# A change to a kernel

A Trainium2 kernel in raw Bass. Each change is traced through the code before it is run; then its result is given, and at the end why.

## The inputs

From the reference program:

~~~python
kernel_name = 'mk_prb_d2_jaxref_r4_c7d531'
~~~

The reference program's inputs, by name, type and shape:

~~~text
L0_attn_hidden_states: float32 [4, 1024, 256]
L0_attn_alpha: float32 [1, 1, 256]
L0_attn_fc_w: float32 [256, 256]
L0_attn_fc_b: float32 [256]
L0_attn_fc_r_w: float32 [256, 256]
L0_attn_fc_r_b: float32 [256]
L0_attn_fc_i_w: float32 [256, 256]
L0_attn_fc_i_b: float32 [256]
L0_attn_fc_gate_w: float32 [256, 256]
L0_attn_fc_gate_b: float32 [256]
L0_attn_norm_w: float32 [256]
L0_attn_norm2_w: float32 [256]
L0_attn_mlp_gate_w: float32 [768, 256]
L0_attn_mlp_gate_b: float32 [768]
L0_attn_mlp_fc_w: float32 [768, 256]
L0_attn_mlp_fc_b: float32 [768]
L0_attn_out_w: float32 [256, 768]
L0_attn_out_b: float32 [256]
L0_ffn_fast_b: float32 [16, 16]
L0_ffn_w_fc: float32 [1024, 256]
L0_ffn_w_proj: float32 [256, 1024]
L0_ffn_u: float32 [1024, 16]
L0_ffn_v: float32 [16, 256]
L0_ffn_gate: float32 []
L1_attn_norm_w: float32 [256]
L1_attn_skip_w: float32 [512, 256]
L1_attn_in_w: float32 [512, 256]
L1_attn_conv_w: float32 [512, 4]
L1_attn_conv_b: float32 [512]
L1_attn_wd1: float32 [64, 512]
L1_attn_wd2: float32 [512, 64]
L1_attn_wd2_b: float32 [512]
L1_attn_wB: float32 [16, 512]
L1_attn_wC: float32 [16, 512]
L1_attn_A_log: float32 [512, 16]
L1_attn_W_D: float32 [512]
L1_attn_out_w: float32 [256, 512]
L1_ffn_gate_w: float32 [256, 8]
L1_ffn_gate_b: float32 [8]
L1_ffn_w1: float32 [8, 256, 2048]
L1_ffn_b1: float32 [8, 2048]
L1_ffn_w2: float32 [8, 1024, 256]
L1_ffn_b2: float32 [8, 256]
~~~

## The kernel

This version passes the check below. Parts that the changes do not touch are left out, as marked.

~~~python
import math
from contextlib import ExitStack
import concourse.bass as bass
from concourse import mybir
P = 128
F32 = mybir.dt.float32
F32R = mybir.dt.float32r
BF16 = mybir.dt.bfloat16
I32 = mybir.dt.int32
U32 = mybir.dt.uint32
ALU = mybir.AluOpType
ACT = mybir.ActivationFunctionType
AX_X = mybir.AxisListType.X
NTOK = 4096
SEQ = 1024
D = 256
KD = D // P
T = 512
NCH = NTOK // T
# ... lines 20 to 24 left out
KH = HID // P
# ... lines 26 to 29 left out
BANKS = 8
# ... lines 31 to 42 left out
NE = 8
TOPK = 2
FF = 1024
KF = FF // P
NJ = NTOK // P
NPICK = TOPK * NJ
S = 256
NT = (NTOK * TOPK + NE * (S - 1)) // S
assert NT % 2 == 1
NSLOT = NT * S
TMAX = NTOK // S
# ... lines 54 to 58 left out
    first, n = {}, 1
    for name, times in steps:
        first[name] = n
# ... lines 62 to 69 left out
def layer0(nc, dram):
# ... lines 71 to 87 left out
    with ExitStack() as ctx:
        def sb(name, shape, dt=F32):
            return ctx.enter_context(nc.sbuf_tensor(name, shape, dt))
        def sem(name):
            return ctx.enter_context(nc.semaphore(name))
        bank = [ctx.enter_context(nc.psum_tensor(f"bank{i}", [P, T], F32)) for i in range(BANKS)]
# ... lines 94 to 104 left out
        brow = sb("brow", [P, D])
# ... lines 106 to 117 left out
        sp = sb("sp", [P, 3, KD])
# ... lines 119 to 146 left out
        spare = sb("spare", [P, T])
# ... lines 148 to 163 left out
        carry = sb("carry", [P, KD])
        keep = sb("keep", [P, 1])
        filled = [sem(f"filled{i}") for i in range(BANKS)]
        drained = [sem(f"drained{i}") for i in range(BANKS)]
# ... lines 168 to 174 left out
        s_zero, zero_out = sem("s_zero"), sem("zero_out")
# ... lines 176 to 182 left out
        s_ln = sem("s_ln")
# ... lines 184 to 187 left out
        s_scan = sem("s_scan")
        s_carry = sem("s_carry")
# ... lines 190 to 199 left out
        def wait_filled(eng, g, c):
            b, i = place[g]
            eng.wait_ge(filled[b], c * uses[b] + (uses[b] + i + 1))
        def wait_drained(eng, g, c):
            b, i = place[g]
            eng.wait_ge(drained[b], c * uses[b] + (uses[b] + i + 1))
# ... lines 206 to 372 left out
            def decay(c):
                for k in range(KD):
                    wait_drained(act, f"R{k}", c)
                    if k == 0:
                        act.wait_ge(s_scan, (c + 1) * KD + KD)
                    act.activation(aT[:, k], rT[:, k], ACT.Exp, scale=ca[:, k:k + 1]).then_inc(s_a, 1)
# ... lines 379 to 674 left out
        def _(pe):
# ... lines 676 to 702 left out
            def turn(g, src, k, c):
# ... lines 704 to 707 left out
            def mean_columns():
                wait_drained(pe, "R1", -1)
                pe.wait_ge(s_prepd, PREPD["half_f"] + 1)
                for m in range(KH):
                    at = m % (KH // 2) * P
                    last = mm(bank[0][:, m:m + 1], half_f[:, m // (KH // 2), at:at + P], ident[:, 0:1], start=True, stop=True)
                last.then_inc(p_prep, 1)
            def spread():
                pe.wait_ge(s_prepd, PREPD["scale_col"] + 1)
                for m in range(KH):
                    at = m % (KH // 2) * P
                    if m % (KH // 2) == 0:
                        wait_drained(pe, f"I{m // (KH // 2)}", -1)
                    last = mm(bank[1 + m // (KH // 2)][0:LR, at:at + P], scale_col[:, 1, m:m + 1].to_broadcast([P, LR]),
                              ident[:], start=True, stop=True)
                last.then_inc(p_prep, 1)
# ... lines 724 to 880 left out
E_IN = 512
KE = E_IN // P
NST = 16
DR = 64
TAPS = 4
PAD = TAPS - 1
# ... lines 887 to 889 left out
for _name, _n in (("norm_w", KD), ("conv_w", KE * TAPS), ("conv_b", KE), ("dt_b", KE), ("A_log", KE * NST),
                  ("W_D", KE)):
    V1[_name] = _at
    _at += _n
# ... lines 894 to 914 stand in the diff
        else:
            p = q + 1
        return p if 0 <= p < NCH else None
    slots = [(-2, n) for n in range(24, NU)] + [(q, n) for q in range(-1, NCH) for n in range(NU)]
    order = [(ahead[n], chunk_of(ahead[n], q)) for q, n in slots if n in ahead and chunk_of(ahead[n], q) is not None]
    order += [(g, NCH - 1) for g in ("T2", "T3", "O0", "O1")]
    turn = {key: k for k, key in enumerate(order)}
    bT = nc.dram_tensor("scratch_bT", (NCH, NST, T), F32, kind="Internal").ap()
    with ExitStack() as ctx:
        def sb(name, shape, dt=F32):
            return ctx.enter_context(nc.sbuf_tensor("m_" + name, shape, dt))
        def sem(name):
            return ctx.enter_context(nc.semaphore("m_" + name))
        y = ctx.enter_context(nc.psum_tensor("m_y", [P, SUB, HALF * P], F32))
        da = [ctx.enter_context(nc.psum_tensor(f"m_da{i}", [P, HALF, T], F32)) for i in range(NA)]
        cb = ctx.enter_context(nc.psum_tensor("m_cb", [P, T], F32))
        rb = ctx.enter_context(nc.psum_tensor("m_rb", [P, T], F32))
        dram["held"] = ExitStack()
        first = dram["held"].enter_context(nc.sbuf_tensor("m_first", [P, KE * (PAD + 2 * T) + 2 * KD * E_IN], F32))
        w_first = dram["held"].enter_context(nc.semaphore("m_w_first"))
        dram["first"], dram["w_first"] = first, w_first
        xpad = first[:, 0:KE * (PAD + 2 * T)].rearrange("p (e t) -> p e t", e=KE)
        w_si = first[:, KE * (PAD + 2 * T):].rearrange("p (k n) -> p k n", k=KD)
# ... lines 938 to 940 left out
        w_dt = sb("w_dt", [DR, E_IN])
# ... lines 942 to 946 left out
        xr = sb("xr", [P, KD, T])
        xres = xr[:].rearrange("p k t -> p (k t)").rearrange("p (s d) -> p s d", d=D)
        spare = sb("spare", [P, 4, KE, T])
        cv, ez, w, lw = spare[:, 1], spare[:, 1], spare[:, 2], spare[:, 3]
        y1 = spare[:, 0]
# ... lines 952 to 958 stand in the diff
        dr = drb[0:DR]
        brow = drb[DR:DR + 2 * NST]
        bc3 = [sb(f"bc3{h}", [3 * 2 * NST, T], BF16) for h in range(2)]
        bc2 = spare[DR:DR + 2 * NST, 1, KE - 2].bitcast(BF16)[:, 0:T]
        diag = sb("diag", [P, KE, P])
        taps = sb("taps", [P, KE * TAPS, P])
        dec0 = sb("dec0", [P, KE // HALF, NST])
        bb = sb("bb", [P, 2, NG, T])
# ... lines 967 to 973 stand in the diff
        carry = sb("carry", [P, NST, KE])
        plan = hc.rearrange("p a b t -> p (a b t)")
        used = [0]
        def part(shape, dt=F32):
            n = math.prod(shape[1:])
            at = used[0]
# ... lines 980 to 987 left out
        pick, oh, wts, ex = part([P, TOPK, NJ]), part([P, NPICK, NE]), part([P, TOPK, NJ]), part([P, 3, NJ])
        upper, ones, io_e, io_m, io_t = part([P, P]), part([P, P]), part([P, NE]), part([P, TMAX]), part([1, NT])
        tot, incl, cmp = part([P, NE, NPICK]), part([P, NE, NPICK]), part([P, NE, TMAX])
        nt, tend, base, dstf = part([P, NE]), part([P, NE]), part([P, NE]), part([P, NPICK])
        before, cmpt, texf, tex = part([P, NPICK, NE]), part([1, NT, NE]), part([1, NT]), part([1, NT], I32)
        ext = part([P, NJ, EXT])
        onesrow = ones[:, 0:NPICK]
        ps_before, ps_total = (y[:].rearrange("p s n -> p (s n)")[:, k * T:(k + 1) * T] for k in range(2))
        res_in = sem("res_in")
        vec_in, w_si_in = sem("vec_in"), sem("w_si_in")
        lg_in, s_c0, s_d, s_ex, s_mm, s_out = sem("lg_in"), sem("c0"), sem("d"), sem("ex"), sem("mm"), sem("plan_out")
        w_in, xr_in, mo_out, b_out = sem("w_in"), sem("xr_in"), sem("mo_out"), sem("b_out")
        b_in = [sem(f"b_in{i}") for i in range(2)]
# ... lines 1001 to 1014 stand in the diff
            eng.wait_ge(drained, turn[g, p] + 1)
        def conv_w(e, k):
            at = V1["conv_w"] + e * TAPS + k
            return vec[:, at:at + 1]
        def column(name, e):
            return vec[:, V1[name] + e:V1[name] + e + 1]
        def region(p, e):
            at = PAD + (p % 2) * T
            return xpad[:, e, at:at + T]
# ... lines 1024 to 1027 left out
        def _(sp):
            sp.dma_start(lg, dram["logits"]).then_inc(lg_in, 16)
            sp.dma_start(vec[:], dram["vec1"]).then_inc(vec_in, 16)
            sp.dma_start(w_si, dram["w_si"]).then_inc(w_si_in, 16)
            sp.dma_start(xr[:], dram["xrT"][0:P]).then_inc(xr_in, 16)
            for tile, src in w_loads:
                sp.dma_start(tile, src).then_inc(w_in, 16)
            def load_rows(j):
                if j >= NJ:
                    return
                if j >= 2:
                    sp.wait_ge(picks_out[j % 2], 16 * TOPK * (j // 2))
# ... lines 1040 to 1051 stand in the diff
                sp.wait_ge(s_row, p + 1)
                sp.dma_start(bT[p], brow[0:NST]).then_inc(b_out, 16)
            def load_b(G):
                p, j = G // 8, G % 4
                if p >= NCH:
                    return
                if G % 8 == 0:
                    sp.wait_ge(b_out, 16 * (p + 1))
                if G >= 2:
                    sp.wait_ge(s_bx, (G - 1) * NG)
                src = bT[p:p + 1, j * NG:(j + 1) * NG, :].to_broadcast([P, NG, T])
                sp.dma_start(bb[:, G % 2], src).then_inc(b_in[G % 2], 16)
            def store_rows(p, j):
                wait_drained(sp, f"O{j}", p)
                at = T + p * T + 2 * j * P
                sp.dma_start(dram["mo"][at:at + 2 * P, :].rearrange("(s p) d -> p s d", p=P), mo[:]).then_inc(mo_out, 16)
            sp.wait_ge(s_d, D_STEPS)
            sp.dma_start(dram["ext"], ext).then_inc(s_out, 16)
            sp.dma_start(dram["tex"], tex).then_inc(s_out, 16)
            sp.wait_ge(s_out, 32)
# ... lines 1072 to 1107 stand in the diff
                load_b(8 * q + 9)
                more_rows(32 * q + 24)
            wait_filled(sp, "CV3", NCH - 1)
            sp.wait_ge(tex0_in, 16)
            e = sp.value_load(tex0[0:1, 0:1], min_val=0, max_val=NE - 1)
            sp.dma_start(first[:, 0:2 * KD * FF].rearrange("p (k n) -> p k n", k=KD),
# ... lines 1114 to 1118 left out
            at = T + NTOK - T
            sp.dma_start(dram["mo"][at:at + 2 * P, :].rearrange("(s p) d -> p s d", p=P), mo[:]).then_inc(mo_out, 16)
            wait_drained(sp, "O1", NCH - 1)
            at = T + NTOK - 2 * P
# ... lines 1123 to 1125 left out
        def _(pool):
# ... lines 1127 to 1135 left out
            pool.affine_select(out=upper, in_=ones, compare_op=ALU.is_gt, fill=0.0, base=0, pattern=[[1, P]],
                               channel_multiplier=-1).then_inc(s_c0, 1)
            pool.iota(io_e, pattern=[[1, NE]], base=0, channel_multiplier=0,
                      allow_small_or_imprecise_dtypes=True).then_inc(s_c0, 1)
            pool.iota(io_m, pattern=[[S, TMAX]], base=0, channel_multiplier=0,
                      allow_small_or_imprecise_dtypes=True).then_inc(s_c0, 1)
            pool.iota(ext[:, :, 0].bitcast(I32), pattern=[[P, NJ]], base=T, channel_multiplier=1).then_inc(s_c0, 1)
            pool.iota(io_t, pattern=[[1, NT]], base=0, channel_multiplier=0,
                      allow_small_or_imprecise_dtypes=True).then_inc(s_c0, 1)
# ... lines 1145 to 1158 stand in the diff
                if n == 2 and q >= 1:
                    times_x(q, 1)
                if p >= NCH or p < 0:
                    return
                if n == 16:
                    pool.wait_ge(s_row, p + 1)
                    pool.wait_ge(s_hi, p + 1)
                    alone(q, n)
                    pool.tensor_tensor(bcr, brow, bc3[p % 2][DR:DR + 2 * NST], ALU.subtract).then_inc(s_res, 1)
                    pool.wait_ge(s_res, p + 1)
                if n == 19:
                    pool.wait_ge(s_mid, 2 * p + 2)
                    alone(q, n)
                    pool.tensor_tensor(bc3[p % 2][0:2 * NST], bcr, bc2, ALU.subtract).then_inc(s_low, 1)
                    pool.wait_ge(s_low, p + 1)
                if p == 0:
                    return
                if n in (24, 29):
                    j = (n - 24) // 5
                    cols = slice(HALF * j, HALF * (j + 1))
                    pool.wait_ge(s_wm, 4 * p + 2 * j + 2)
                    pool.tensor_tensor(w[:, cols], ez[:, cols], w[:, cols], ALU.subtract).then_inc(s_c, 1)
                if n in (26, 30):
# ... lines 1182 to 1188 stand in the diff
                    cols = slice(HALF * j, HALF * (j + 1))
                    pool.wait_ge(s_lw, 2 * p + j + 1)
                    pool.tensor_tensor(dl[p % 2][:, cols], lw[:, cols], dl[p % 2][:, cols], ALU.add).then_inc(s_dl, 1)
                if n == 28:
                    times_x(p, 0)
            def inputs(u):
# ... lines 1195 to 1197 left out
                if n % NG == 0:
                    G = u // NG
                    pool.wait_ge(b_in[G % 2], 16 * (G // 2 + 1))
                if u >= NB:
                    pool.wait_ge(s_scan, u - NB + 1)
# ... lines 1203 to 1210 stand in the diff
                    pool.wait_ge(rows_in[j % 2], 32 * (j // 2 + 1))
                at = k * NJ + j
                pool.indirect_dma_start(dram["rec"][:, :], bass.IndirectOffsetOnAxis(ap=dst[:, at:at + 1], axis=0),
                                        rows[:, j % 2, :], None).then_inc(picks_out[j % 2], 16)
            pool.wait_ge(s_d, D_STEPS)
            for a in range(PRE):
                spread_rows(a)
            for u in range(AHEAD):
                inputs(u)
# ... lines 1220 to 1227 stand in the diff
        @block.scalar
        def _(act):
            act.wait_ge(vec_in, 16)
            act.activation(A[:], vec[:, V1["A_log"]:V1["A_log"] + KE * NST], ACT.Exp).then_inc(s_prep, 1)
            act.wait_ge(s_id, 2)
            for e in range(KE):
                for k in range(TAPS):
                    act.activation(taps[:, e * TAPS + k], ident[:], ACT.Copy, scale=conv_w(e, k)).then_inc(s_diag, 1)
            for e in range(KE):
# ... lines 1237 to 1253 stand in the diff
            def silu(p):
                wait_drained(act, "CV3", p)
# ... lines 1256 to 1267 stand in the diff
                act.activation(bc3[p % 2][DR:DR + 2 * NST, :], rb[DR:DR + 2 * NST], ACT.Copy).then_inc(s_hi, 1)
                act.activation(dr, rb[0:DR], ACT.Copy).then_inc(drained, 1)
            def take_rest(p):
                act.wait_ge(s_res, p + 1)
                act.activation(bc2, bcr, ACT.Copy).then_inc(s_mid, 1)
                act.wait_ge(s_mid, 2 * p + 1)
                act.activation(bc3[p % 2][2 * NST:4 * NST, :], bc2, ACT.Copy).then_inc(s_mid, 1)
# ... lines 1275 to 1287 left out
            def extra(q, n):
                p = q + 1
                g = ahead.get(n - 1)
                own = None if g is None else chunk_of(g, q)
                if own is not None:
                    if g[:2] == "IN":
                        take_in(own, int(g[2:]))
                    elif g[:2] == "CV":
                        take_conv(own, int(g[2:]))
                    elif g[:2] == "SK":
                        take_skip(own, int(g[2:]))
                    elif g == "BD":
                        take_rows(own)
                    elif g[:2] == "DT":
                        take_step(own, int(g[2:]))
                    elif g[0] == "T":
# ... lines 1304 to 1311 stand in the diff
                    if n in (20, 24):
                        half = (n - 20) // 4
                        wait_drained(act, f"DT{2 * half + 1}", p)
                        both = ez[:, HALF * half:HALF * (half + 1)]
                        act.activation(both, both, ACT.Exp, scale=-1.0).then_inc(s_ez, 1)
                    if n == 24:
                        act.wait_ge(s_ez, 2 * p + 2)
                        act.activation(lw, ez, ACT.Ln, bias=1.0).then_inc(s_ln, 1)
                    if n in (21, 25):
                        half = (n - 21) // 4
                        both = slice(HALF * half, HALF * (half + 1))
                        act.wait_ge(s_ez, 2 * p + half + 1)
                        act.activation(w[:, both], ez[:, both], ACT.Identity, bias=1.0).then_inc(s_wm, 1)
                    if n in (22, 26):
                        half = (n - 22) // 4
                        both = slice(HALF * half, HALF * (half + 1))
                        act.wait_ge(s_wm, 4 * p + 2 * half + 1)
                        act.activation(w[:, both], w[:, both], ACT.Identity, bias=-1.0).then_inc(s_wm, 1)
            def decay(u):
                q, n = u // NU, u % NU
                j = n // NST
                if n % NST == 0:
                    act.wait_ge(s_dl, 2 * q + j + 1)
                    act.wait_ge(s_A, 1)
                    if q % 2 == 1:
                        if q >= 3:
                            act.wait_ge(s_fix, (q // 2 - 1) * NU + (j + 1) * NST)
                        e = HALF * j + 1
                        act.activation(dec0[:, j], A[:, e * NST:(e + 1) * NST], ACT.Exp,
                                       scale=dl[q % 2][:, e, 0:1]).then_inc(s_dec, 1)
                if u >= NA:
                    act.wait_ge(s_scan, u - NA + 1)
                for i in range(HALF):
                    e = HALF * j + i
                    at = e * NST + n % NST
                    act.activation(da[u % NA][:, i, i:T], dl[q % 2][:, e, i:T], ACT.Exp, scale=A[:, at:at + 1]).then_inc(s_exp, 1)
            def resume(u):
                q, n = u // NU, u % NU
                j = n // NST
                if q % 2 == 1:
                    act.wait_ge(s_bx, u + 1)
                    act.wait_ge(s_carry, q // 2 * NU + n + 1)
                    act.wait_ge(s_dec, q // 2 * 2 + j + 1)
                    first_in = bx[:, u % NB, 1, 0:1]
                    act.activation(first_in, carry[:, n % NST, HALF * j + 1:HALF * j + 2], ACT.Identity, bias=first_in,
                                   scale=dec0[:, j, n % NST:n % NST + 1]).then_inc(s_fix, 1)
            def keep(u):
                q, n = u // NU, u % NU
                if q % 2 == 0:
                    act.wait_ge(s_scan, u + 1)
# ... lines 1362 to 1378 stand in the diff
                keep(u)
                if u + 2 < STEPS:
                    resume(u + 2)
                extra(u // NU, u % NU)
# ... lines 1383 to 1385 left out
            wait_filled(act, "O1", NCH - 1)
            act.activation(mo2, da[0][:, 0].rearrange("p (s d) -> p s d", s=2), ACT.Copy).then_inc(drained, 1)
        @block.vector
        def _(dve):
            done = [0]
            def step(ins, wait=True):
                ins.then_inc(s_d, 1)
                done[0] += 1
                if wait:
# ... lines 1395 to 1402 stand in the diff
            dve.wait_ge(s_prep, 1)
            dve.tensor_scalar(A[:], A[:], -1.0, None, ALU.mult).then_inc(s_A, 1)
            dve.wait_ge(vec_in, 16)
            dve.wait_ge(w_si_in, 16)
            for k in range(KD):
                dve.tensor_scalar(w_si[:, k], w_si[:, k], vec[:, V1["norm_w"] + k:V1["norm_w"] + k + 1], None,
                                  ALU.mult).then_inc(s_prep, 1)
            dve.wait_ge(s_d, NJ)
# ... lines 1411 to 1439 left out
            step(dve.tensor_tensor(before, before, oh, ALU.mult))
            step(dve.tensor_reduce(dstf, before, AX_X, ALU.add))
            step(dve.tensor_copy(dst[:], dstf))
            step(dve.tensor_tensor(cmpt, io_t.rearrange("p (t o) -> p t o", o=1).to_broadcast([1, NT, NE]),
                                   over(tend[0:1, :], NT), ALU.is_ge))
            step(dve.tensor_reduce(texf, cmpt, AX_X, ALU.add))
# ... lines 1446 to 1463 stand in the diff
                if j == 1:
# ... lines 1465 to 1485 stand in the diff
                dve.wait_ge(s_cb, u + 1)
                dve.wait_ge(s_scan, u + 1)
                if u >= 4:
# ... lines 1489 to 1496 stand in the diff
                    finish(q, 0)
            finish(NCH - 1, 1)
        @block.tensor
        def _(pe):
            mm = pe.matmul
# ... lines 1502 to 1529 stand in the diff
                    e = int(g[1:])
                    pe.wait_ge(s_y1, 2 * p + e // HALF + 1)
                    for s in range(SUB):
                        last = pe.transpose(rb[:, s * P:(s + 1) * P], y1T[:, s, e % HALF * P:(e % HALF + 1) * P], ident[:])
# ... lines 1534 to 1546 stand in the diff
                    pe.wait_ge(res_in, 16 * (p + 1))
                    for s in (2 * j, 2 * j + 1):
                        at = slice((s % 2) * D, (s % 2 + 1) * D)
                        mm(to[:, at], ident[:], xres[:, s], start=(s % 2 == 0), stop=False, skip_group_check=True)
                        for e in range(KE):
                            last = mm(to[:, at], y1[:, e, s * P:(s + 1) * P], w_out[:, e],
                                      start=False, stop=(e == KE - 1 and s % 2 == 1), skip_group_check=True)
                last.then_inc(filled, 1)
            def pieces(q, n):
                if n in ahead:
                    p = chunk_of(ahead[n], q)
                    if p is not None:
                        piece(ahead[n], p)
            def spread(u):
                q, n = u // NU, u % NU
                if n == 0:
                    pe.wait_ge(s_low, q + 1)
                    pe.wait_ge(s_hi, q + 1)
                    pe.wait_ge(s_mid, 2 * q + 2)
                if u >= 1:
# ... lines 1567 to 1582 stand in the diff
                pe.wait_ge(s_hc, u + 1)
                if u + 1 < STEPS:
                    spread(u + 1)
# ... lines 1586 to 1592 stand in the diff
                            mm(y[:, s, i * P:(i + 1) * P], xs[q % 2][:, e, s * P:(s + 1) * P], diag[:, e],
                               start=(s % 2 + i == 0), stop=False, skip_group_check=True)
                for s in range(SUB):
                    for i in range(HALF):
                        last = mm(y[:, s, i * P:(i + 1) * P], hc[:, u % 4, i, s * P:(s + 1) * P], ident[:], is_transpose=True,
                                  start=False, stop=(n % NST == NST - 1 and s % 2 + i == 2), skip_group_check=True)
                last.then_inc(s_y, 1)
# ... lines 1600 to 1606 left out
SPLITS = 2 * PAIRS
def experts(nc, dram):
    with ExitStack() as ctx:
        def sb(name, shape, dt=F32):
            return ctx.enter_context(nc.sbuf_tensor("e_" + name, shape, dt))
        def sem(name):
            return ctx.enter_context(nc.semaphore("e_" + name))
# ... lines 1614 to 1621 left out
        first, w_first = dram["first"], dram["w_first"]
# ... lines 1623 to 1646 left out
        s_turn, s_xT, s_h, s_sg, s_ac, s_o, s_y = (sem("turn"), sem("xT"), sem("h"), sem("sg"), sem("ac"), sem("o"),
                                                   sem("y"))
        block = ctx.enter_context(nc.Block())
        H0, AC0, AL0, AH0, O0, WL0, Y0, X0, W0 = 2 * KF, KF, KF, KF, 2 * KF, 2 * SPLITS, 3, 2, 2
# ... lines 1651 to 1661 left out
        def piece(w, mm):
            return w[:].rearrange("p k (j n) -> p k j n", j=2)[:, :, :, 2 * mm * P:(2 * mm + 2) * P]
# ... lines 1664 to 1697 left out
        def _(sp):
# ... lines 1699 to 1704 left out
            def load_rows(t, i):
                sp.wait_ge(s_turn, t + 1)
                sp.wait_ge(s_w, t + 1)
                sp.dma_start(xg[i][:], dram["rec"][bass.ds(t * S, S), :].rearrange("(s p) d -> p s d", p=P)).then_inc(x_in[i], 16)
# ... lines 1709 to 1750 left out
        def _(act):
# ... lines 1752 to 1766 left out
            def tile(t, g, i, follows):
                act.wait_ge(b1_in[i], g * 16 + 16)
                for m in range(KF):
                    act.wait_ge(s_h, t * KF + (H0 + m + 1))
                    act.wait_ge(s_ac, t * KF + (AC0 + m - 1))
                    act.activation(sg[:, m % 2], hbank[m % HR][:, 1], ACT.Silu,
                                   bias=b1[i][:, KF + m:KF + m + 1]).then_inc(s_sg, 1)
# ... lines 1774 to 1786 left out
        def _(dve):
# ... lines 1788 to 1798 left out
            def low(t, i, mm):
# ... lines 1800 to 1802 left out
                both = slice(2 * mm, 2 * mm + 2)
# ... lines 1804 to 1953 left out
~~~

## The check

Each version is built for the chip and then run in the instruction-level simulator with its race detector on. The run must end, and the outputs must be finite and agree with the reference within bounds. A version can fail by a data race, a semaphore race, a deadlock, NaN or inf, wrong values, a read of memory that it has not written, or a refusal by the build. The simulator fills memory that was never written with NaN and refuses most reads of bytes that still belong to an earlier tile.

## Change 1, to the kernel above

~~~diff
--- before.py
+++ after.py
@@ -894,21 +894,23 @@
 NV1 = _at
 def mamba(nc, dram):
     HALF = KE // 2
-    NB = 5
+    NB = 4
+    NH = 3
     NA = 2
     NG = 4
     NU = 2 * NST
     STEPS = NCH * NU
     C0 = DR + NST
     AHEAD = 3
-    PRE = 14
-    ahead = {0: "SK0", 1: "CV0", 2: "SK1", 3: "CV1", 4: "SK2", 5: "CV2", 6: "SK3", 7: "CV3", 8: "T2", 9: "T3", 10: "O0",
-             12: "O1", 14: "BD", 16: "DT0", 18: "DT1", 20: "DT2", 22: "DT3", 24: "IN0", 25: "T0", 26: "IN1", 27: "T1",
+    PRE = 6
+    scatter_at = [u for u in range(STEPS) if u % 5 == 2 or u % 5 == 4 and u < 5 * 8][:NPICK - PRE]
+    ahead = {1: "SK0", 2: "CV0", 3: "T2", 4: "SK1", 5: "CV1", 6: "T3", 7: "SK2", 8: "CV2", 10: "SK3", 11: "CV3", 13: "O0",
+             14: "BD", 16: "DT0", 18: "DT1", 19: "O1", 21: "DT2", 22: "DT3", 24: "IN0", 25: "T0", 26: "IN1", 27: "T1",
              28: "IN2", 30: "IN3"}
     def chunk_of(g, q):
         if g[:2] == "IN":
             p = q + 2
-        elif g in ("T0", "T1"):
+        elif g in ("T0", "T1") or g[:2] == "SK":
             p = q
         elif g[0] == "O" or g in ("T2", "T3"):
             p = q - 1
@@ -952,7 +954,7 @@
         y1T = sb("y1T", [P, SUB, HALF * P])
         bcr = spare[DR:DR + 2 * NST, 1, KE - 1]
         xs = [sb(f"xs{h}", [P, KE, T]) for h in range(2)]
-        sk = [sb(f"sk{h}", [P, KE, T]) for h in range(2)]
+        sk = sb("sk", [P, KE, T])
         dl = [sb(f"dl{h}", [P, KE, T]) for h in range(2)]
         ux = sb("ux", [P, KE, T])
         drb = sb("drb", [DR + 2 * NST, T])
@@ -967,7 +969,7 @@
         work = sb("work", [P, NB + 4, HALF, T])
         bx, hc = work[:, 0:NB], work[:, NB:NB + 4]
         rows = sb("rows", [P, 2, REC])
-        hh = sb("hh", [P, 2, HALF, T])
+        hh = sb("hh", [P, NH, HALF, T])
         mo = sb("mo", [P, 2, D])
         mo2 = hh[:, 0, 0].rearrange("p (s d) -> p s d", d=D)
         dst = sb("dst", [P, NPICK], I32)
@@ -1001,14 +1003,24 @@
         rows_in, picks_out = [sem(f"rows_in{i}") for i in range(2)], [sem(f"picks_out{i}") for i in range(2)]
         s_id, s_sel, s_pad, s_prep, s_A = sem("s_id"), sem("s_sel"), sem("s_pad"), sem("s_prep"), sem("s_A")
         filled, drained = sem("filled"), sem("drained")
-        s_silu, s_dec, s_fix, s_zero = sem("s_silu"), sem("s_dec"), sem("s_fix"), sem("s_zero")
+        s_silu, s_skip, s_dec, s_fix, s_zero = sem("s_silu"), sem("s_skip"), sem("s_dec"), sem("s_fix"), sem("s_zero")
         s_row, s_ez, s_ln, s_wm, s_c, s_lw, s_dl, s_ux = (sem("s_row"), sem("s_ez"), sem("s_ln"), sem("s_wm"), sem("s_c"),
                                                          sem("s_lw"), sem("s_dl"), sem("s_ux"))
-        s_exp, s_bx, s_cb, s_scan, s_carry, s_hc, s_y = (sem("s_exp"), sem("s_bx"), sem("s_cb"), sem("s_scan"), sem("s_carry"),
+        s_relu, s_exp, s_bx, s_cb, s_scan, s_carry, s_hc, s_y = (sem("s_relu"), sem("s_exp"), sem("s_bx"), sem("s_cb"), sem("s_scan"), sem("s_carry"),
                                                          sem("s_hc"), sem("s_y"))
         s_y1, s_diag, s_hi, s_res, s_mid, s_low = (sem("s_y1"), sem("s_diag"), sem("s_hi"), sem("s_res"), sem("s_mid"),
                                                    sem("s_low"))
         block = ctx.enter_context(nc.Block())
+        halves = [da[i][:, h] for i in range(NA) for h in range(HALF)]
+        early = dict(zip(("IN0", "IN1", "IN2", "IN3", "CV0", "CV1", "CV2", "CV3", "BD", "DT0", "DT1", "DT2", "DT3"),
+                         halves + [rb[:]] + halves[0:3] + [rb[:]] + halves))
+        def bank(g, p):
+            return early[g] if p == 0 and g in early else rb[:]
+        def wait_silu(eng, p):
+            if p == 0:
+                wait_drained(eng, "CV3", 0)
+            else:
+                eng.wait_ge(s_silu, p)
         def wait_filled(eng, g, p):
             eng.wait_ge(filled, turn[g, p] + 1)
         def wait_drained(eng, g, p):
@@ -1040,12 +1052,11 @@
                 sp.dma_start(rows[:, j % 2, 0:D], dram["xn1"][j * P:(j + 1) * P, :]).then_inc(rows_in[j % 2], 16)
                 sp.dma_start(rows[:, j % 2, D:REC], dram["ext"][:, j, :]).then_inc(rows_in[j % 2], 16)
             def load_xr(p):
-                wait_filled(sp, "SK3", p - 1)
                 sp.dma_start(xr[:], dram["xrT"][p * P:(p + 1) * P]).then_inc(xr_in, 16)
             def load_res(p):
-                if p + 2 < NCH:
-                    wait_filled(sp, "SK3", p + 2)
-                if p > 0:
+                if p + 1 < NCH:
+                    wait_filled(sp, "SK3", p + 1)
+                else:
                     wait_filled(sp, "O1", p - 1)
                 sp.dma_start(xres, dram["x1p"][p * T:(p + 1) * T, :].rearrange("(s p) d -> p s d", p=P)).then_inc(res_in, 16)
             def store_b(p):
@@ -1072,36 +1083,45 @@
             sp.dma_start(tex0[:], dram["tex"][0:1, 0:1]).then_inc(tex0_in, 16)
             load_rows(0)
             load_rows(1)
+            wait_filled(sp, "IN3", 0)
             load_xr(1)
             store_b(0)
             load_b(0)
             load_b(1)
-            for j in range(2, PRE // TOPK + 1):
-                load_rows(j)
+            for j in range(2, NJ):
+                if TOPK * j < PRE or scatter_at[TOPK * j - PRE] < 8:
+                    load_rows(j)
             def more_rows(at):
-                for j in range(PRE // TOPK + 1, NJ):
-                    first = 5 * (TOPK * j - PRE) + 2
-                    if at + 8 <= first < at + 16:
+                for j in range((PRE + TOPK - 1) // TOPK, NJ):
+                    if at + 8 <= scatter_at[TOPK * j - PRE] < at + 16:
                         load_rows(j)
             for q in range(NCH):
+                if q + 1 < NCH:
+                    wait_filled(sp, "IN3", q + 1)
+                else:
+                    wait_filled(sp, "O1", q - 2)
+                load_xr(q)
                 load_b(8 * q + 2)
                 load_b(8 * q + 3)
                 more_rows(32 * q + 0)
+                load_b(8 * q + 4)
                 if q > 0:
                     load_res(q - 1)
-                load_b(8 * q + 4)
+                load_b(8 * q + 5)
+                more_rows(32 * q + 8)
                 if q > 0:
                     store_rows(q - 1, 0)
+                if q + 1 < NCH:
+                    store_b(q + 1)
+                load_b(8 * q + 6)
+                if q > 0:
                     store_rows(q - 1, 1)
                 if q + 2 < NCH:
                     if q > 0:
                         wait_filled(sp, "O1", q - 1)
+                    else:
+                        wait_filled(sp, "SK3", q)
                     load_xr(q + 2)
-                load_b(8 * q + 5)
-                more_rows(32 * q + 8)
-                if q + 1 < NCH:
-                    store_b(q + 1)
-                load_b(8 * q + 6)
                 load_b(8 * q + 7)
                 more_rows(32 * q + 16)
                 load_b(8 * q + 8)
@@ -1145,14 +1165,14 @@
             def alone(q, n):
                 if q >= 0:
                     pool.wait_ge(s_bx, min(q * NU + n + AHEAD + 1, STEPS))
-                    stores = [a // TOPK % 2 for a in range(PRE + (q * NU + n + 3) // 5)]
+                    stores = [a // TOPK % 2 for a in range(PRE + sum(v <= q * NU + n for v in scatter_at))]
                     for i in range(2):
                         if i in stores:
                             pool.wait_ge(picks_out[i], 16 * stores.count(i))
             def times_x(p, j):
                 cols = slice(HALF * j, HALF * (j + 1))
                 pool.wait_ge(s_dl, 2 * p + j + 1)
-                pool.wait_ge(s_silu, 2 * p + 1)
+                wait_silu(pool, p)
                 pool.tensor_tensor(ux[:, cols], dl[p % 2][:, cols], xs[p % 2][:, cols], ALU.mult).then_inc(s_ux, 1)
             def extra(q, n):
                 p = q + 1
@@ -1182,7 +1202,7 @@
                     j = (n - 26) // 4
                     cols = slice(HALF * j, HALF * (j + 1))
                     pool.wait_ge(s_c, 2 * p + j + 1)
-                    pool.wait_ge(s_ln, p + 1)
+                    pool.wait_ge(s_ln, p + 2)
                     pool.tensor_tensor(lw[:, cols], lw[:, cols], w[:, cols], ALU.add).then_inc(s_lw, 1)
                 if n in (27, 31):
                     j = (n - 27) // 4
@@ -1203,8 +1223,17 @@
                 cols = slice(HALF * (n // NST), HALF * (n // NST + 1))
                 slot = bb[:, (u // NG) % 2, n % NG:n % NG + 1]
                 pool.tensor_tensor(bx[:, u % NB], ux[:, cols], slot.to_broadcast([P, HALF, T]), ALU.mult).then_inc(s_bx, 1)
-            for n in range(NU):
-                extra(-1, n)
+            bcr0, bc20 = spare[DR:DR + 2 * NST, 0, KE - 1], spare[DR:DR + 2 * NST, 0, KE - 2].bitcast(BF16)[:, 0:T]
+            pool.wait_ge(s_row, 1)
+            pool.wait_ge(s_hi, 1)
+            pool.tensor_tensor(bcr0, brow, bc3[0][DR:DR + 2 * NST], ALU.subtract).then_inc(s_res, 1)
+            pool.wait_ge(s_res, 1)
+            pool.tensor_copy(bc20, bcr0).then_inc(s_mid, 1)
+            pool.wait_ge(s_mid, 1)
+            pool.tensor_copy(bc3[0][2 * NST:4 * NST], bc20).then_inc(s_mid, 1)
+            pool.wait_ge(s_mid, 2)
+            pool.tensor_tensor(bc3[0][0:2 * NST], bcr0, bc20, ALU.subtract).then_inc(s_low, 1)
+            pool.wait_ge(s_low, 1)
             def spread_rows(a):
                 j, k = a // TOPK, a % TOPK
                 if k == 0:
@@ -1220,8 +1249,8 @@
             for u in range(STEPS):
                 if u + AHEAD < STEPS:
                     inputs(u + AHEAD)
-                if u % 5 == 2 and PRE + u // 5 < NPICK:
-                    spread_rows(PRE + u // 5)
+                if u in scatter_at:
+                    spread_rows(PRE + scatter_at.index(u))
                 extra(u // NU, u % NU)
             for i in range(2):
                 pool.wait_ge(picks_out[i], 16 * NPICK // 2)
@@ -1237,17 +1266,19 @@
                 act.activation(diag[:, e], ident[:], ACT.Copy, scale=column("W_D", e)).then_inc(s_diag, 1)
             def take_in(p, e):
                 wait_filled(act, f"IN{e}", p)
-                act.activation(region(p, e), rb[:], ACT.Copy).then_inc(drained, 1)
+                act.activation(region(p, e), bank(f"IN{e}", p), ACT.Copy).then_inc(drained, 1)
             def take_conv(p, e):
                 wait_filled(act, f"CV{e}", p)
-                if p >= 1:
-                    act.wait_ge(s_dl, 2 * p)
+                act.wait_ge(s_dl, 2 * p)
                 act.activation(cv[:, e], rb[:], ACT.Identity, bias=column("conv_b", e)).then_inc(drained, 1)
+            def silu_first(e):
+                wait_filled(act, f"CV{e}", 0)
+                act.activation(xs[0][:, e], bank(f"CV{e}", 0), ACT.Silu, bias=column("conv_b", e)).then_inc(drained, 1)
             def take_skip(p, s):
                 wait_filled(act, f"SK{s}", p)
-                if p >= 2:
-                    act.wait_ge(s_y1, 2 * (p - 1))
-                act.activation(sk[p % 2][:, s], rb[:], ACT.Copy).then_inc(drained, 1)
+                if p >= 1:
+                    act.wait_ge(s_y1, 2 * p)
+                act.activation(sk[:, s], rb[:], ACT.Copy).then_inc(drained, 1)
             def take_turn(p, e):
                 wait_filled(act, f"T{e}", p)
                 act.activation(y1[:, e], rb[:], ACT.Copy).then_inc(drained, 1)
@@ -1256,12 +1287,25 @@
                 if p >= 2:
                     act.wait_ge(s_ux, 2 * (p - 1))
                 act.activation(xs[p % 2][:], cv, ACT.Silu).then_inc(s_silu, 1)
-                act.activation(sk[p % 2][:], sk[p % 2][:], ACT.Silu).then_inc(s_silu, 1)
+            def silu_skip(p):
+                wait_drained(act, "SK3", p)
+                act.activation(sk[:], sk[:], ACT.Silu).then_inc(s_skip, 1)
+            def rows_first():
+                wait_filled(act, "BD", 0)
+                act.activation(dr, rb[0:DR], ACT.Copy).then_inc(drained, 1)
+                act.activation(brow, rb[DR:DR + 2 * NST], ACT.Copy).then_inc(s_row, 1)
+                act.activation(bc3[0][DR:DR + 2 * NST, :], rb[DR:DR + 2 * NST], ACT.Copy).then_inc(s_hi, 1)
+            def step_first(half):
+                both = slice(HALF * half, HALF * (half + 1))
+                for e in range(HALF * half, HALF * (half + 1)):
+                    wait_filled(act, f"DT{e}", 0)
+                    act.activation(ez[:, e], bank(f"DT{e}", 0), ACT.Abs, bias=column("dt_b", e)).then_inc(drained, 1)
+                wait_drained(act, f"DT{HALF * (half + 1) - 1}", 0)
+                act.activation(ez[:, both], ez[:, both], ACT.Exp, scale=-1.0).then_inc(s_ez, 1)
             def take_rows(p):
                 wait_filled(act, "BD", p)
-                if p >= 1:
-                    act.wait_ge(b_out, 16 * p)
-                    act.wait_ge(s_low, p)
+                act.wait_ge(b_out, 16 * p)
+                act.wait_ge(s_low, p)
                 if p >= 2:
                     act.wait_ge(s_cb, (p - 1) * NU)
                 act.activation(brow, rb[DR:DR + 2 * NST], ACT.Copy).then_inc(s_row, 1)
@@ -1304,8 +1348,10 @@
                         take_turn(own, int(g[1:]))
                     else:
                         take_out(own, int(g[1:]))
+                if q >= 0 and n == 14:
+                    silu_skip(q)
                 if 0 <= p < NCH:
-                    if n == 10:
+                    if n == 12:
                         silu(p)
                     if n == 17:
                         take_rest(p)
@@ -1362,17 +1408,25 @@
                     if q >= 2:
                         act.wait_ge(s_scan, u - NU + 1)
                     j = n // NST
-                    act.activation(carry[:, n % NST, HALF * j:HALF * (j + 1)], hh[:, u % 2, :, T - 1], ACT.Copy).then_inc(s_carry, 1)
-            for q, n in slots[:8 + NU]:
-                if (q, n) == (-1, 27):
-                    extra(q, n)
-                    for u in range(2):
-                        decay(u)
-                    continue
-                extra(q, n)
-                if (q, n) == (-2, 28):
-                    act.wait_ge(s_d, 2 * NJ + 1)
-                    act.activation(ex[:, 1], ex[:, 0], ACT.Exp).then_inc(s_ex, 1)
+                    act.activation(carry[:, n % NST, HALF * j:HALF * (j + 1)], hh[:, u % NH, :, T - 1], ACT.Copy).then_inc(s_carry, 1)
+            for e in range(KE):
+                take_in(0, e)
+            act.wait_ge(s_d, 2 * NJ + 1)
+            act.activation(ex[:, 1], ex[:, 0], ACT.Exp).then_inc(s_ex, 1)
+            for e in range(KE):
+                silu_first(e)
+            rows_first()
+            for half in range(2):
+                step_first(half)
+            for half in range(2):
+                both = slice(HALF * half, HALF * (half + 1))
+                act.wait_ge(s_ez, half + 1)
+                act.activation(lw[:, both], ez[:, both], ACT.Ln, bias=1.0).then_inc(s_ln, 1)
+            take_in(1, 0)
+            for u in range(2):
+                decay(u)
+            for e in range(1, KE):
+                take_in(1, e)
             for u in range(STEPS):
                 if u + 2 < STEPS:
                     decay(u + 2)
@@ -1395,8 +1449,6 @@
                     dve.wait_ge(s_d, done[0])
             def over(row, k):
                 return row.rearrange("p (o n) -> p o n", o=1).to_broadcast([row.shape[0], k, row.shape[1]])
-            for i in range(NA):
-                dve.memset(da[i][:, 1, 0:1], 0.0).then_inc(s_zero, 1)
             dve.wait_ge(lg_in, 16)
             for j in range(NJ):
                 step(dve.max(m8[:, j], lg[:, j]), False)
@@ -1446,18 +1498,34 @@
             step(dve.tensor_scalar(texf, texf, float(NE - 1), None, ALU.min))
             step(dve.tensor_copy(tex, texf))
             assert done[0] == D_STEPS, done[0]
-            for j in range(2):
+            for e in range(KE):
+                wait_drained(dve, f"DT{e}", 0)
+                dve.tensor_scalar(dl[0][:, e], bank(f"DT{e}", 0), column("dt_b", e), 0.0, ALU.add, ALU.max).then_inc(s_relu, 1)
+            wait_drained(dve, "DT3", 0)
+            dve.wait_ge(s_relu, KE)
+            for i in range(NA):
+                dve.memset(da[i][:, 1, 0:1], 0.0).then_inc(s_zero, 1)
+            def below(j):
+                cols = slice(HALF * j, HALF * (j + 1))
+                dve.wait_ge(s_ez, j + 1)
+                dve.tensor_scalar(w[:, cols], ez[:, cols], 1.0, None, ALU.add).then_inc(s_wm, 1)
+                dve.wait_ge(s_wm, 2 * j + 1)
+                dve.tensor_scalar(w[:, cols], w[:, cols], -1.0, None, ALU.add).then_inc(s_wm, 1)
+            def delta_first(j):
                 cols = slice(HALF * j, HALF * (j + 1))
                 dve.wait_ge(s_wm, 2 * j + 2)
                 dve.tensor_tensor(w[:, cols], ez[:, cols], w[:, cols], ALU.subtract).then_inc(s_c, 1)
                 dve.wait_ge(s_c, j + 1)
-                dve.wait_ge(s_ln, 1)
+                dve.wait_ge(s_ln, j + 1)
                 dve.tensor_tensor(lw[:, cols], lw[:, cols], w[:, cols], ALU.add).then_inc(s_lw, 1)
                 dve.wait_ge(s_lw, j + 1)
                 dve.tensor_tensor(dl[0][:, cols], lw[:, cols], dl[0][:, cols], ALU.add).then_inc(s_dl, 1)
                 dve.wait_ge(s_dl, j + 1)
-                dve.wait_ge(s_silu, 1)
+                wait_silu(dve, 0)
                 dve.tensor_tensor(ux[:, cols], dl[0][:, cols], xs[0][:, cols], ALU.mult).then_inc(s_ux, 1)
+            below(0)
+            below(1)
+            delta_first(0)
             def finish(p, j):
                 u = p * NU + (j + 1) * NST
                 dve.wait_ge(s_y, u)
@@ -1465,21 +1533,21 @@
                     wait_filled(dve, "T1", p)
                 elif p >= 1:
                     wait_filled(dve, "T3", p - 1)
-                dve.wait_ge(s_silu, 2 * p + 2)
-                dve.tensor_tensor(y1T[:], y[:], sk[p % 2][:, :, HALF * j * P:HALF * (j + 1) * P], ALU.mult).then_inc(s_y1, 1)
+                dve.wait_ge(s_skip, p + 1)
+                dve.tensor_tensor(y1T[:], y[:], sk[:, :, HALF * j * P:HALF * (j + 1) * P], ALU.mult).then_inc(s_y1, 1)
             dve.wait_ge(s_zero, NA)
             for u in range(STEPS):
                 q, n = u // NU, u % NU
                 j = n // NST
                 dve.wait_ge(s_bx, u + 1)
-                if u >= 2:
-                    dve.wait_ge(s_hc, u - 1)
-                if u >= 2 and ((u - 2) // NU) % 2 == 0:
-                    dve.wait_ge(s_carry, (u - 2) // NU // 2 * NU + (u - 2) % NU + 1)
+                if u >= NH:
+                    dve.wait_ge(s_hc, u - NH + 1)
+                if u >= NH and ((u - NH) // NU) % 2 == 0:
+                    dve.wait_ge(s_carry, (u - NH) // NU // 2 * NU + (u - NH) % NU + 1)
                 dve.wait_ge(s_exp, (u + 1) * HALF)
                 if q % 2 == 1:
                     dve.wait_ge(s_fix, q // 2 * NU + n + 1)
-                dve.tensor_tensor_scan(hh[:, u % 2].rearrange("p i t -> p (i t)"), da[u % NA][:].rearrange("p i t -> p (i t)"),
+                dve.tensor_tensor_scan(hh[:, u % NH].rearrange("p i t -> p (i t)"), da[u % NA][:].rearrange("p i t -> p (i t)"),
                                        bx[:, u % NB].rearrange("p i t -> p (i t)"),
                                        0.0 if q % 2 == 0 else carry[:, n % NST, HALF * j:HALF * j + 1],
                                        ALU.mult, ALU.add).then_inc(s_scan, 1)
@@ -1489,8 +1557,10 @@
                     dve.wait_ge(s_y, u - 3)
                 else:
                     dve.wait_ge(s_out, 32)
-                dve.tensor_tensor(hc[:, u % 4], hh[:, u % 2],
+                dve.tensor_tensor(hc[:, u % 4], hh[:, u % NH],
                                   cb[:].rearrange("p (o t) -> p o t", o=1).to_broadcast([P, HALF, T]), ALU.mult).then_inc(s_hc, 1)
+                if u == 0:
+                    delta_first(1)
                 if n == 0 and q > 0:
                     finish(q - 1, 1)
                 if n == NST:
@@ -1502,28 +1572,29 @@
             pe.wait_ge(w_si_in, 16)
             pe.wait_ge(s_prep, 1 + KD)
             pe.wait_ge(s_id, 2)
-            pe.wait_ge(s_sel, 4)
-            pe.wait_ge(s_diag, KE * TAPS + KE)
-            pe.wait_ge(s_pad, 1)
             def piece(g, p):
                 last_out = (g, p) == ("O1", NCH - 1)
-                to = da[0][:, 0] if last_out else rb[:]
-                if turn[g, p] > 0 and not last_out:
+                to = da[0][:, 0] if last_out else bank(g, p)
+                if g[:2] == "CV" and p == 0:
+                    wait_drained(pe, f"IN{g[2:]}", 0)
+                elif (p > 0 or g not in early) and not last_out:
                     pe.wait_ge(drained, turn[g, p])
                 if g[:2] == "IN":
                     e = int(g[2:])
                     if e == 0:
-                        pe.wait_ge(xr_in, p * 16 + 16)
+                        pe.wait_ge(xr_in, 16 * max(1, 2 * p))
                     col = E_IN + e * P
                     for k in range(KD):
-                        last = mm(rb[:], w_si[:, k, col:col + P], xr[:, k], start=(k == 0), stop=(k == KD - 1))
+                        last = mm(to, w_si[:, k, col:col + P], xr[:, k], start=(k == 0), stop=(k == KD - 1))
                 elif g[:2] == "CV":
                     e = int(g[2:])
                     at = (p % 2) * T
                     for k in range(TAPS):
-                        last = mm(rb[:], taps[:, e * TAPS + k], xpad[:, e, at + k:at + k + T], start=(k == 0), stop=(k == PAD))
+                        last = mm(to, taps[:, e * TAPS + k], xpad[:, e, at + k:at + k + T], start=(k == 0), stop=(k == PAD))
                 elif g[:2] == "SK":
                     s = int(g[2:])
+                    if s == 0:
+                        pe.wait_ge(xr_in, 16 * min(2 * p + 3, 2 * NCH))
                     for k in range(KD):
                         last = mm(rb[:], xr[:, k, s * P:(s + 1) * P], w_si[:, k, 0:E_IN], start=(k == 0), stop=(k == KD - 1))
                 elif g[0] == "T":
@@ -1534,13 +1605,16 @@
                 elif g == "BD":
                     if p == 0:
                         pe.wait_ge(w_in, 16 * len(w_loads))
-                    pe.wait_ge(s_silu, 2 * p + 1)
+                    if p > 0:
+                        wait_silu(pe, p)
                     for e in range(KE):
+                        if p == 0:
+                            wait_drained(pe, f"CV{e}", 0)
                         last = mm(rb[0:DR + 2 * NST, :], w_x[:, e], xs[p % 2][:, e], start=(e == 0), stop=(e == KE - 1))
                 elif g[:2] == "DT":
                     e = int(g[2:])
                     wait_drained(pe, "BD", p)
-                    last = mm(rb[:], w_dt[:, e * P:(e + 1) * P], dr, start=True, stop=True)
+                    last = mm(to, w_dt[:, e * P:(e + 1) * P], dr, start=True, stop=True)
                 else:
                     j = int(g[1:])
                     wait_drained(pe, "T3", p)
@@ -1567,16 +1641,24 @@
                     pe.wait_ge(s_hc, u)
                 at = n % NST
                 mm(cb[:], sel[:, at:at + 1].to_broadcast([3 * 2 * NST, P]), bc3[q % 2][:], start=True, stop=True).then_inc(s_cb, 1)
-            for q, n in slots[:8 + NU]:
-                if (q, n) == (-1, 24):
-                    spread(0)
-                pieces(q, n)
-                if (q, n) == (-2, 30):
-                    pe.wait_ge(s_c0, 6)
-                    pe.wait_ge(s_d, 2 * NJ + 1 + 1 + 1)
-                    r = oh.rearrange("p a e -> p (a e)")
-                    mm(ps_before, upper, r, start=True, stop=True).then_inc(s_mm, 1)
-                    mm(ps_total, ones, r, start=True, stop=True).then_inc(s_mm, 1)
+            for e in range(KE):
+                piece(f"IN{e}", 0)
+            pe.wait_ge(s_diag, KE * TAPS)
+            pe.wait_ge(s_pad, 1)
+            piece("CV0", 0)
+            pe.wait_ge(s_c0, 6)
+            pe.wait_ge(s_d, 2 * NJ + 1 + 1 + 1)
+            r = oh.rearrange("p a e -> p (a e)")
+            mm(ps_before, upper, r, start=True, stop=True).then_inc(s_mm, 1)
+            mm(ps_total, ones, r, start=True, stop=True).then_inc(s_mm, 1)
+            for g in ("CV1", "CV2", "CV3", "BD", "DT0", "DT1", "DT2", "DT3"):
+                piece(g, 0)
+            piece("IN0", 1)
+            pe.wait_ge(s_sel, 4)
+            spread(0)
+            for e in range(1, KE):
+                piece(f"IN{e}", 1)
+            pe.wait_ge(s_diag, KE * TAPS + KE)
             for u in range(STEPS):
                 q, n = u // NU, u % NU
                 j = n // NST
@@ -1586,7 +1668,7 @@
                 if n % NST == 0:
                     if u > 0:
                         pe.wait_ge(s_y1, u // NST)
-                    pe.wait_ge(s_silu, 2 * q + 1)
+                    wait_silu(pe, q)
                     for s in range(SUB):
                         for i in range(HALF):
                             e = HALF * j + i
~~~

### Trace

1. Hunks in order.
   - Constants: NB 5 to 4, NH=3, PRE 14 to 6, new `scatter_at`, new `ahead` table, SK now belongs to chunk q.
   - Buffers: one `sk`; `hh` has three slots.
   - Names: `s_skip`, `s_relu`, `halves`, `early`, `bank`, `wait_silu`.
   - SP: `load_xr`, `load_res`, row loads, reordered loop.
   - Pool: `alone`, `s_ln` threshold, direct chunk 0 row split, scatter schedule.
   - ACT: `silu_first`, `rows_first`, `step_first`, `silu_skip`, `carry` slot, new prologue.
   - DVE: chunk 0 relu, later da memset, `below`, `delta_first`, scan and finish waits.
   - PE: chunk 0 banks, `xr_in` thresholds, prologue, `wait_silu`.

2. Turn order. `slots` yields IN0..3(0) as 0-3, CV(0) 4-7, BD 8, DT 9-12, IN(1) 13-16, then SK0(0), CV0(1) and on. PE issues IN, CV0, the two plan matmuls, CV1-3, BD, DT, IN(1). ACT drains in that same order, so both counters match `turn`.

3. Early banks. The list has 4+1+3+1+4 = 13 entries for 13 names. CV0 uses rb, CV1..3 use halves 0..2, BD rb, DT0..3 halves 0..3. Could CV1 overwrite unread IN0? It waits `IN1` drained (drained ≥ 2), which follows IN0. BD waits each CV drained before its matmul, covering rb after CV0. DT waits BD drained (9), past all CV reads. Each half is 512 fp32, one 2 KiB bank, so PE writing DT1 and ACT reading DT0 are in different banks, which is what the Trainium skill's PSUM page asks.

4. `rows_first` increments `drained` before its two other rb reads. Who rewrites rb next? IN0(1), which waits `drained` 13. The DT activations giving 10..13 follow those reads on ACT, whose queue the skill's PSUM page calls strict FIFO. DT0..3(0) do not touch rb. Closed.

5. da banks are also read by DVE: `dve.tensor_scalar(dl[0][:, e], bank(...)...)` waits DT e drained, so ACT has finished with that bank. `decay(0)` overwrites da[0] only after `s_dl` 1, which comes from `delta_first(0)`, behind `s_relu` KE and the memsets. The memset cell [1,0] is spared by `da[...][:, i, i:T]`.

6. Chunk 0 step values. ez is Abs then exp(-x); `below` takes `s_wm` to 1,2 then 3,4; `delta_first` waits 2 and 4. `s_ln` reaches 2 from the two halves, then one per chunk: Pool's p=1 wait is 3, met by ACT at n=24. `delta_first(1)` runs after DVE's u=0; `take_conv(1)` rewrites ez at ACT n=3 only after `s_dl` 2. ACT's later `s_wm` increments come after that wait too, so writers of the counter are ordered.

7. Row split. Pool uses spare 0 (y1) for bcr0 and bc20, since spare 1 is being written as ez. Writes and reads are separated by `s_res` 1, `s_mid` 1, 2 and `s_low` 1. y1 is next written by T0(0) at ACT n=26, after `take_rows(1)` waited `s_low` 1. ACT's `take_rest(1)` needs `s_res` 2, so `s_mid` 3 cannot precede 2. `tensor_copy` on Pool has SBUF operands only.

8. xr counts. Loads: initial 16, load_xr(1) 32, q=0 gives load_xr(0) 48 then load_xr(2) 64, q=1 gives 80 and 96. SK(0) waits 48, IN(2) 64, SK(1) 80, IN(3) 96. At q=6 only one load (15 in all), SK(6) waits 15×16; at q=7 the sixteenth, SK(7) waits min(17,16)×16. Does xres overwrite live xr? `load_res(q-1)` waits SK3(q) filled; `load_xr(q+2)` waits O1(q-1). At q=7 `load_xr(7)` waits O1(5), the last user. No two unfinished loads share a threshold.

9. Late w_si: SK(7) now runs after CV3(7), while SP later writes `first[:, 0:2*KD*FF]`, 4096 floats. xpad holds 4×1027 = 4108 floats and w_si starts after it, so this write leaves it untouched. IN and CV users of xpad are done by CV3(7). Lines 1114 to 1118 are left out.

10. Scatter. `scatter_at` is 2,4,7,9,12,14,17,19,...; 51+8 = 59 candidates cut to 58 = 64-6. The prologue loads j=2,3,4 (6 picks, then first uses at 2 and 7). more_rows(0) loads j=5 (12), more_rows(8) j=6,7 (17, 22), more_rows(16) j=8 (27). j=7 waits picks at u=12,14; Pool reaches u=14 needing bb group 4, already issued. Last even index 56 is u=242, inside the covered windows.

11. SP order as deadlock suspicion, for q≥1: load_b(8q+4), load_res (PE n=10), load_b(8q+5), rows, O0 store (ACT n=14), store_b (ACT n=15), load_b(8q+6), O1 store (ACT n=20), load_b(8q+7). Pool needs group 5 at n=17, 6 at n=21, 7 at n=25. ACT n=20 needs scans to n=21, covered by group 5. Each wait is met before the withheld group is needed.

12. NB=4: `inputs(u+3)` waits `s_scan` u, whose scans need bx no later than u. Pool at n=16 waits ACT n=15, which needs scan count 16, with 20 bx ready. No cycle.

13. NH=3: scan u waits `s_hc` u-2 and the carry of u-3, so both readers of slot u%3 have finished. `keep` uses the same modulus. mo2 lies in slot 0, used by u=255; its write waits O1(7) filled, which follows T3, finish(7,1), `s_y` 256 and hc 255.

14. One sk. `take_skip(p)` waits `s_y1` 2p, given by finish(p-1,1) at DVE n=0; SK0 is taken at ACT n=2. `silu_skip(q)` at n=14 waits SK3 drained (taken n=11) and precedes finish(q,0) at DVE n=16 via `s_skip`. CV3 is taken at n=12, just ahead of `silu(p)`; BD waits `s_silu` p at PE n=14. `s_silu` counts one per chunk from p=1, matching.

15. Even chunks start a new 1024-token sequence, so the conv pad needs no copy; IN(2) writes region 0 at n≥25, after CV(1) has read its tail. Space falls: sk loses 8192 bytes, work loses 4096 and hh gains 4096.

16. Weighing: no fault was found. The riskiest new access is the reuse of da halves for chunk 0 with DVE reading DT results, closed by `s_relu`, then `decay(0)`'s wait on `s_dl` 1. The remaining doubt is in unprinted helper lines. Forecast: the version should pass.

Verdict before the run: it passes the check (chance of passing: 84 in 100).

### Result

The version passed the check.

## Why change 1 passed

A near version failed with a data race:

~~~text
PsumBankConflict: PSUM bank conflict (core 0): Activation READ(m_da0) and the earlier DVE READ(m_da0) both use PSUM bank 2, partitions 0-31, and nothing orders them: the earlier instruction is DVE instruction #929 and engine Activation is only synchronized with DVE instructions through #898.
[cut]
~~~

From that version to this one:

~~~diff
--- before.py
+++ after.py
@@ -1109,4 +1109,5 @@
                     load_res(q - 1)
                 load_b(8 * q + 5)
+                more_rows(32 * q + 8)
                 if q > 0:
                     store_rows(q - 1, 0)
@@ -1122,5 +1123,4 @@
                         wait_filled(sp, "SK3", q)
                     load_xr(q + 2)
-                more_rows(32 * q + 8)
                 load_b(8 * q + 7)
                 more_rows(32 * q + 16)
@@ -1500,5 +1500,5 @@
             assert done[0] == D_STEPS, done[0]
             for e in range(KE):
-                wait_filled(dve, f"DT{e}", 0)
+                wait_drained(dve, f"DT{e}", 0)
                 dve.tensor_scalar(dl[0][:, e], bank(f"DT{e}", 0), column("dt_b", e), 0.0, ALU.add, ALU.max).then_inc(s_relu, 1)
             wait_drained(dve, "DT3", 0)
~~~

The easiest place to break is chunk 0's step. ACT's `step_first` and DVE's new relu both read `bank(f"DT{e}", 0)`, one PSUM bank.

The rule is stated by the Trainium skill's PSUM page and confirmed by the message: two engines may not touch one bank and quadrant at once, and two reads collide too. A shared wait on the producer gives no order between readers.

In the near version DVE had `wait_filled(dve, f"DT{e}", 0)`, the matmul signal that also releases ACT's `ACT.Abs`. The message reports Activation READ and DVE READ of `m_da0`, bank 2, unordered. `m_y` fills two banks, so the pair is likely the DT0 Abs and the DT0 relu.

Here `wait_drained(dve, f"DT{e}", 0)` waits for the increment attached to that Abs. DVE therefore starts on each bank after ACT has finished it. While ACT reads DT1, DVE reads DT0 in another bank.

ACT returns to these banks only from `decay(0)` on, behind `s_dl` 1. That increment follows `dve.wait_ge(s_relu, KE)` and the memsets.

The moved `more_rows(32 * q + 8)` has no part in the message; its separate effect is not run. On a chip the near version's overlap would be a PSUM collision by the skill page, with wrong read data possible (not run).

The trace in hindsight. The forecast was right. Step 5 decided it: "waits DT e drained, so ACT has finished with that bank" rests on the very wait the near version lacked. Step 16 credits `s_relu` and `s_dl`, which guard only the later overwrite, not the two reads.

Step 11 is false: "ACT n=20 needs scans to n=21". `decay(22)` and `keep(20)` wait for `s_scan` 21, so scans end at n=20. It also omits `resume(22)` on odd chunks, which needs 23 bx; group 5 covers both.

Step 9 leaves lines 1114 to 1118 open, and the left-out parts of `inputs` stay unread. The result settles these for the simulator only.

To carry over. When a change adds a second engine reading a PSUM bank, check that it waits for the first reader's completion and not just for the matmul that filled the bank, since ScalarE and VectorE reads of one bank and quadrant collide.
